# A change to a kernel

A Trainium2 kernel in raw Bass. Each change is traced through the code before it is run; then its result is given, and at the end why.

## The inputs

The reference program's inputs, by name, type and shape:

~~~text
x: float32 [8, 512, 256]
ctx_512: float32 [8, 1024, 128]
L0_attn_conv_w: float32 [256, 1, 3, 3]
L0_attn_pe_w: float32 [256, 256]
L0_attn_qkv_w: float32 [768, 256]
L0_attn_out_w: float32 [256, 256]
L0_xattn_Wk: float32 [256, 256]
L0_xattn_bk: float32 [256]
L0_xattn_Wq: float32 [256, 256]
L0_xattn_bq: float32 [256]
L0_xattn_Wv: float32 [256, 256]
L0_xattn_bv: float32 [256]
L0_xattn_Wck: float32 [128, 256]
L0_xattn_bck: float32 [256]
L0_xattn_Wcq: float32 [256, 256]
L0_xattn_bcq: float32 [256]
L0_xattn_Wcv: float32 [128, 256]
L0_xattn_bcv: float32 [256]
L0_xattn_Wp: float32 [256, 256]
L0_xattn_bp: float32 [256]
L0_ffn_signatures_raw: float32 [64, 256]
L0_ffn_knot_values: float32 [8]
L0_ffn_temperature: float32 [1]
L0_ffn_compress_w1: float32 [256, 64]
L0_ffn_compress_b1: float32 [64]
L0_ffn_compress_w2: float32 [64, 2]
L0_ffn_compress_b2: float32 [2]
L0_ffn_spline_w1: float32 [64, 2, 16]
L0_ffn_spline_b1: float32 [64, 16]
L0_ffn_spline_w2: float32 [64, 16, 1]
L0_ffn_spline_b2: float32 [64, 1]
L0_ffn_directions: float32 [64, 256]
L0_ffn_norm_gamma: float32 [256]
L0_ffn_norm_beta: float32 [256]
L0_ffn_output_scale: float32 [1]
~~~

## The kernel

This version passes the check below. Parts that the changes do not touch are left out, as marked.

~~~python
import concourse.bass as bass
from concourse import mybir
from collections import namedtuple
from contextlib import ExitStack
class Steps:
    def __init__(self, sem, per_batch, b):
        self.sem, self.per_batch, self.b, self.n = sem, per_batch, b, 0
    def mark(self, instruction):
        instruction.then_inc(self.sem, 1)
        self.n += 1
    def wait(self, engine):
        engine.wait_ge(self.sem, self.b * self.per_batch + self.n)
    def end(self):
        assert self.n == self.per_batch, (self.n, self.per_batch)
def decoder_layer(nc, x, xT, ctxT, conv_w, peT, qkT, vT, outT, Wk, bk, Wq, bq, Wv, bv, Wck, bck, Wcq, bcq,
# ... lines 16 to 22 left out
    B, S, D = x.shape
    CC, SC = ctxT.shape[1:]
    H, HD, P = 16, 16, 128
    KD = D // P
    NT = S // P
    NC = SC // P
    RH = S // H
    TILES = signatures.shape[0]
    CL, TPC = 8, TILES // 8
    NK = knots.shape[0]
    HID = cw1.shape[1]
    G = sw1.shape[2]
    SCALE = 1.0 / HD ** 0.5
    GW, GH = 32, 4
# ... lines 37 to 39 left out
    ST = CL + TILES
    T_W1 = D
# ... lines 42 to 44 left out
    TABLE = T_B2 + 1
    PARAMS = TABLE - D
    SELF, CROSS = 0, 1
    STEPS = NT + NC
# ... lines 49 to 51 left out
    ALL_STEPS = HG * STEPS
    RING, EXP_RING = 4, 4
    BURST = 4
# ... lines 55 to 78 stand in the diff
    FFN_STEPS = 70
    SIG_STEPS = 24
    ctx = ExitStack()
    with ctx:
        def sb(name, shape, dt=fp32):
            return ctx.enter_context(nc.sbuf_tensor(name, shape, dt))
        def sem(name):
            return ctx.enter_context(nc.semaphore(name))
        conv_sb = sb("conv_sb", [P, KD, 3])
        pe_sb = sb("pe_sb", [P, KD, D])
        qk_sb, v_sb = sb("qk_sb", [P, KD, 2 * D]), sb("v_sb", [P, KD, D])
        out_sb = sb("out_sb", [P, KD, D])
        wq_sb, wk_sb, wv_sb = sb("wq_sb", [P, KD, D]), sb("wk_sb", [P, KD, D]), sb("wv_sb", [P, KD, D])
        wcq_sb, wck_sb, wcv_sb = sb("wcq_sb", [P, KD, D]), sb("wck_sb", [P, D]), sb("wcv_sb", [P, D])
        wp_sb = sb("wp_sb", [P, KD, D])
# ... lines 94 to 105 left out
        cw1_sb, cb1_col = sb("cw1_sb", [P, KD, HID]), sb("cb1_col", [HID, 1])
        cw2_sb, cb2_row = sb("cw2_sb", [HID, 2]), sb("cb2_row", [P, 2])
# ... lines 108 to 114 left out
        comp = sb("comp", [P, NT, 2])[:]
# ... lines 116 to 120 left out
        x_res = sb("x_res", [P, NT, D])
        r_sb = sb("r_sb", [P, NT, D])
        y_sb = sb("y_sb", [P, NT, D])
        v_nat = sb("v_nat", [P, NT, D], bf16)
        qk_nat = sb("qk_nat", [P, NT, 2, CHUNKS, GW], bf16)
        o1T = sb("o1T", [P, KD, S], bf16)
        v1 = sb("v1", [P, H, 4, GW], bf16)
# ... lines 128 to 130 left out
        k_c = sb("k_c", [P, HG, SC])
        v_flat = sb("v_flat", [P, STEPS * H * (HD + 1) + GW - HD - 1])
        v_all = v_flat[:, 0:STEPS * H * (HD + 1)].rearrange("p (t h j) -> p t h j", t=STEPS, h=H)
# ... lines 134 to 141 stand in the diff
        masked = sb("masked", [P, GH, S], bf16)
        stats, mv = sb("stats", [P, 4, NT, 6]), sb("mv", [P, 4, NT, 2])
        ln_var, ln_r = sb("ln_var", [P, 4, NT]), sb("ln_r", [P, 4, NT])
        s1 = work[:, 0:2048].bitcast(bf16).rearrange("p (a t n) -> p a t n", a=2, t=NT)
        e1 = work[:, 2048:2048 + 1024 * E1_SLOTS].bitcast(bf16).rearrange("p (a t n) -> p a t n", a=E1_SLOTS, t=NT)
        p1T = work[:, 2048 + 1024 * E1_SLOTS:2048 + 2048 * E1_SLOTS].bitcast(bf16).rearrange("p (a t j n) -> p a t j n", a=E1_SLOTS, t=NT, j=4)
# ... lines 148 to 174 left out
        hT = sig_work[:].rearrange("p a d -> p (a d)")
        expertT = work[0:TILES, (PT_SLOTS - 1) * GH * S:(PT_SLOTS - 1) * GH * S + S]
        bank = ctx.enter_context(nc.psum_tensor("bank", [P, 8, 512], fp32))
        def bankb(i, n=1):
            return bank[:, i:i + n, :].rearrange("p a n -> p (a n)").bitcast(bf16)
        waited = {e: sem(f"waited_{n}") for n, e in (("pe", nc.tensor), ("dve", nc.vector), ("pool", nc.gpsimd), ("sp", nc.sync))}
        w_first, w_in, pad_ready = (sem(n) for n in ("w_first", "w_in", "pad_ready"))
        x_in, xn_in, ctx_in = sem("x_in"), sem("xn_in"), sem("ctx_in")
        const_ready, init_step = sem("const_ready"), sem("init_step")
        sig_tr, sig_ready = sem("sig_tr"), sem("sig_ready")
        dve_step, ffn_step = sem("dve_step"), sem("ffn_step")
        conv_step, conv_done = sem("conv_step"), sem("conv_done")
# ... lines 187 to 193 stand in the diff
        ex_mm, ex_evac, qk_cast, v_cast = (sem(n) for n in ("ex_mm", "ex_evac", "qk_cast", "v_cast"))
        x_tr, x_evac, y_tr, y_evac = (sem(n) for n in ("x_tr", "x_evac", "y_tr", "y_evac"))
        out_mm, res_done, wp_mm = sem("out_mm"), sem("res_done"), sem("wp_mm")
        ln_stats, ln_var_in, ln_rstd, ln_done = ([sem(f"{n}{k}") for k in range(4)] for n in ("ln_stats", "ln_var", "ln_rstd", "ln_done"))
        pj_mm, pj_evac = sem("pj_mm"), sem("pj_evac")
        ck_mm, ck_evac = sem("ck_mm"), sem("ck_evac")
        vj_mm, vj_evac = sem("vj_mm"), sem("vj_evac")
        slot_in, slot_out = sem("slot_in"), sem("slot_out")
# ... lines 202 to 208 stand in the diff
        out_dma = sem("out_dma")
        def own_wait(engine):
            engine.sem_inc(waited[engine], 1)
# ... lines 212 to 214 left out
        weights = [(wck_sb[:], Wck), (bck_col[:], bck), (out_sb[:], wide(outT)), (wq_sb[:], wide(Wq)), (wk_sb[:], wide(Wk)), (wv_sb[:], wide(Wv)),
# ... lines 216 to 222 left out
                   (cb1_col[:], cb1.rearrange("(p o) -> p o", o=1)), (cw2_sb[:], cw2),
                   (cb2_row[:], cb2.partition_broadcast(P)), (table[:, 0:D], directions),
# ... lines 225 to 231 left out
        PAIRS, CTX_PAIRS = (NT + NC) // 2, NC // 2
# ... lines 233 to 280 left out
        def last_exp(at):
            return max(n for n in range(FIRST_LATE, ALL_SCORES) if LATE_EXP_BANKS[(n - FIRST_LATE) % len(LATE_EXP_BANKS)] == at)
        def transposed(b, h):
            per_batch = len(range(h % E1_SLOTS, BY_DMA, E1_SLOTS))
            return (b * per_batch + h // E1_SLOTS + 1) * 16
        block = ctx.enter_context(nc.Block())
        @block.sync
        def _(sp):
            sp.sem_inc(out_dma, FIRST)
            def load_x(b):
                sp.wait_ge(conv_done, FIRST + b * KD)
# ... lines 292 to 300 stand in the diff
                    own_wait(nc.sync)
                sp.dma_start(p1T[:, h % E1_SLOTS].rearrange("p t j n -> p (t j) n"),
                             e1[:, h % E1_SLOTS].rearrange("p t n -> p (t n)"), transpose=True).then_inc(p1T_in[h % E1_SLOTS], 16)
            def load_context(b):
                sp.wait_ge(vj_mm, FIRST + b * PAIRS)
                own_wait(nc.sync)
                sp.wait_ge(ck_mm, FIRST + b * CTX_UNITS)
                own_wait(nc.sync)
                sp.dma_start(ctx_sb[:], ctxT[b]).then_inc(ctx_in, 16)
            def load_residual(b, prev):
                if prev:
                    sp.wait_ge(ln_done[1], b * NT)
                sp.dma_start(x_res[:], x[b].rearrange("(t p) d -> p t d", p=P)).then_inc(xn_in, 16)
            def store(c):
                sp.wait_ge(ln_done[3], (c + 1) * NT)
                sp.dma_start(out[c].rearrange("(t p) d -> p t d", p=P), r_sb[:]).then_inc(out_dma, 16)
# ... lines 317 to 328 left out
            for dst, src in first_weights:
                sp.dma_start(dst, src).then_inc(w_first, 16)
            load_context(0)
            for dst, src in weights:
                sp.dma_start(dst, src).then_inc(w_in, 16)
# ... lines 334 to 340 left out
            sp.wait_ge(out_dma, FIRST + 16 * B)
        @block.gpsimd
        def _(pool):
# ... lines 344 to 356 left out
            for half in range(2):
                one = one_col[:, half:half + 1]
                for g in range(GH):
                    at = GW * g + spare_row(half)
# ... lines 361 to 377 left out
            def first_values(b):
                pool.wait_ge(v_cast, (b + 1) * 2)
                own_wait(nc.gpsimd)
                for q in range(4):
                    for a in range(4):
                        src = v_nat[RH * q:RH * (q + 1), :, :].rearrange("p g (t a j) -> p g t a j", t=4, a=4)[:, :, :, a, :]
                        dst = v1[RH * a:RH * (a + 1), :, :, :].rearrange("p (g q) t j -> p g q t j", q=4)[:, :, q, :, HD * (q % 2):HD * (q % 2 + 1)]
# ... lines 385 to 387 left out
            def rstd(k, n):
                pool.wait_ge(ln_stats[k], (n + 1) * NT)
# ... lines 390 to 393 left out
            def batch(b, prev=True, ahead=True):
# ... lines 395 to 405 left out
                pool.wait_ge(o1_copied, b * KD + 1)
# ... lines 407 to 424 left out
            batch(B - 1, ahead=False)
# ... lines 426 to 428 left out
        def _(act):
            def y_features(j, dst, c):
                act.wait_ge(y_tr, c * 2 + j + 1)
                nc.scalar.copy(dst[:].rearrange("p k n -> p (k n)"), bank[:, 5:7, :].rearrange("p a n -> p (a n)")).then_inc(y_evac, 1)
            def gate_exps(c):
                act.wait_ge(route_mm, c + 1)
                nc.scalar.activation(gates.rearrange("p (t n) -> p t n", t=NT), bank[:, 7, 0:NT * ST].rearrange("p (t n) -> p t n", t=NT)[:, :, 0:CL],
                                     ACT.Exp, scale=temp[:, 2:3]).then_inc(gate_exp, 1)
            def local_exps(c):
                act.wait_ge(sel_ready, c + 1)
# ... lines 439 to 445 stand in the diff
            def first_qk(b, i):
                e = QK_AT[i]
                act.wait_ge(ex_mm, b * EXTRAS + e + 1)
                nc.scalar.copy(qk_nat[:, i, :, :, 0:HD], bank[:, EXTRA_BANKS[e], :].rearrange("p (a c j) -> p a c j", a=2, j=HD)).then_inc(qk_cast, 1)
            def first_v(b):
                for i in range(2):
                    act.wait_ge(ex_mm, b * EXTRAS + V_AT + i + 1)
                    nc.scalar.copy(v_nat[:, 2 * i:2 * i + 2, :].rearrange("p a n -> p (a n)"),
                                   bank[:, EXTRA_BANKS[V_AT + i], :]).then_inc(v_cast, 1)
            def batch(b, prev=True, ahead=True):
                uses, base, c = all_uses[prev], uses_before(b, prev), b - 1
                def exp1(h):
                    if h >= E1_SLOTS:
# ... lines 459 to 471 stand in the diff
                    n = b * (H - BY_DMA) + h - BY_DMA
                    act.wait_ge(tile_tr, n * NT + NT)
                    nc.scalar.copy(p1T[:, h % E1_SLOTS, 2:4].rearrange("p t j n -> p (t j n)"), bankb(1)).then_inc(tile_act, 1)
                def out1(k):
                    act.wait_ge(o1_mm, b * H + 8 * (k + 1))
                    nc.scalar.copy(o1T[:, k, :], bank[:, PV1_BANKS[k], :]).then_inc(o1_copied, 1)
                def features():
                    for k in range(KD):
                        act.wait_ge(x_tr, b * KD + k + 1)
                        nc.scalar.copy(featB[:, k, :], bank[:, k, :]).then_inc(x_evac, 1)
                def context_key(e):
                    u, i = e // 2, 2 * (e // 4) + e % 2
                    half = u % 2
# ... lines 485 to 492 stand in the diff
                            i = 2 * n + half
                            nc.scalar.activation(unit_dst[kind][:, i, :], bank[:, UNIT_BANKS[u], :], ACT.Identity,
                                                 bias=unit_bias[kind][:, i:i + 1], scale=live_col[:, half:half + 1]).then_inc(pj_evac, 1)
                def probabilities(s):
# ... lines 497 to 499 left out
                    for g in range(GH):
                        n = GH * s + g
                        act.wait_ge(sT_mm, b * ALL_SCORES + n + 1)
                        nc.scalar.activation(pT[:, s % PT_SLOTS, g, q0:S], exp_bank(n)[:, 0:S - q0], ACT.Exp,
                                             scale=SCALE).then_inc(pT_ready, 1)
                for h in range(H):
# ... lines 506 to 509 left out
                        out1(0)
                    if prev:
                        if h == 0:
# ... lines 513 to 542 stand in the diff
                y_features(0, featA, c)
# ... lines 544 to 556 stand in the diff
            batch(0, prev=False)
            for b in range(1, B - 2):
                batch(b)
            batch(B - 2)
            batch(B - 1, ahead=False)
            tail(B - 1)
        @block.vector
        def _(dve):
# ... lines 565 to 575 left out
            def add_position(b):
                dve.wait_ge(ex_mm, b * EXTRAS + KD)
                for k in range(KD):
                    nc.vector.tensor_tensor(xs[:, k, :], bank[:, EXTRA_BANKS[k], :], xs[:, k, :], ALU.add).then_inc(ex_evac, 1)
            def first_qk(b, *tiles):
                for i in tiles:
                    dve.wait_ge(qk_cast, b * NT + i + 1)
                    for a, dst in enumerate((q_1, k_1)):
                        nc.vector.transpose(dst[:, i, :], qk_nat[:, i, a].rearrange("p c j -> p (c j)")).then_inc(qk_ready, 1)
            def scores1(b, h):
                u = b * H + h
                for t in range(NT):
                    dve.wait_ge(s1_mm, u * NT + t + 1)
                    if h >= 2:
                        dve.wait_ge(e1_ready, (u - 2) * NT + t + 1)
                    nc.vector.tensor_scalar(s1[:, h % 2, t, :], bank[:, (NT * h + t) % A1_BANKS, :], -SCALE, None, ALU.mult, ALU.min,
                                            accum_out=neg1[:, h % 2, t:t + 1]).then_inc(s1_evac, 1)
            def ln_sums(k, n, src, steps):
# ... lines 594 to 597 left out
                for t in range(NT):
                    nc.vector.bn_aggr(mv[:, k, t, :], stats[:, k, t, :]).then_inc(ln_stats[k], 1)
                dve.wait_ge(ln_stats[k], (n + 1) * NT)
# ... lines 601 to 611 left out
            def second_residual(c, sf):
                for i in range(2):
                    dve.wait_ge(wp_mm, c * 2 + i + 1)
                    half = x_res[:, 2 * i:2 * i + 2, :].rearrange("p a n -> p (a n)")
# ... lines 616 to 678 left out
            def expert_columns(base, uses):
                use = uses["expert",]
                dve.wait_ge(slot_in, base + use + 1)
# ... lines 682 to 688 stand in the diff
                    sf.mark(ins)
                    sf.wait(dve)
                def column(i):
                    return comp[:, :, i:i + 1].broadcast_to([P, NT, G])
                dve.wait_ge(comp_done, c + 1)
                dve.wait_ge(gather_in, c + 1)
                param = bank[:, GATHER_BANKS[0], 0:NT * PARAMS].rearrange("p (t n) -> p t n", t=NT)
                w1, b1, w2, b2 = (a - D for a in (T_W1, T_B1, T_W2, T_B2))
# ... lines 697 to 706 left out
                for t in range(NT):
                    made = nc.vector.scalar_tensor_tensor(z_sb[:, t, :], bank[:, GATHER_BANKS[1 + t // 2], D * (t % 2):D * (t % 2 + 1)],
                                                          mag[:, t:t + 1], r_sb[:, t, :], ALU.mult, ALU.add)
                    if t == NT - 1:
                        made.then_inc(spline_done, 1)
# ... lines 712 to 714 left out
                dve.wait_ge(spline_done, c + 1)
# ... lines 716 to 729 left out
            def batch(b, prev=True, ahead=2):
                st = Steps(dve_step, DVE_STEPS, b)
                uses, base, c = all_uses[prev], uses_before(b, prev), b - 1
                sf = Steps(ffn_step, FFN_STEPS, c)
                def do(ins):
                    st.mark(ins)
# ... lines 736 to 755 stand in the diff
                def transposed_half(h):
                    n = b * (H - BY_DMA) + h - BY_DMA
                    dve.wait_ge(tile_tr, n * NT + 2)
                    nc.vector.tensor_copy(p1T[:, h % E1_SLOTS, 0:2].rearrange("p t j n -> p (t j n)"), bankb(0)).then_inc(tile_dve, 1)
                for h in range(H):
                    sum1(h)
# ... lines 762 to 768 stand in the diff
                    if h + 2 < H:
                        scores1(b, h + 2)
                    if prev:
                        if h == 0:
                            second_residual(c, sf)
                        if h == 1:
                            dve.wait_ge(out_dma, FIRST + (b - 1) * 16)
# ... lines 776 to 783 stand in the diff
                    cluster_gates(c, sf, 1)
                dve.wait_ge(o1_copied, b * KD + KD)
                nc.vector.tensor_copy(featA[:, 1, :].rearrange("p (r c) -> p r c", c=CHUNKS),
# ... lines 787 to 790 left out
                if ahead:
                    first_qk(b + 1, 0)
# ... lines 793 to 839 left out
                def finish(kind, i):
# ... lines 841 to 843 left out
                    y = y_sb[:, :, GH * HD * i:GH * HD * (i + 1)].rearrange("p t (g j) -> p t g j", g=GH)
                    nc.vector.reciprocal(rec[:, kind], o[:, :, :, HD]).then_inc(rec_step, 1)
                    dve.wait_ge(rec_step, b * 2 * HG + n + 1)
                    nc.vector.tensor_tensor(y if kind == SELF else y_tmp[:], o[:, :, :, 0:HD],
                                            rec[:, kind].unsqueeze(3).broadcast_to([P, NT, GH, HD]), ALU.mult).then_inc(slot_out, 1)
# ... lines 849 to 851 left out
                for m in range(LEAD):
                    if m == NT + 2:
                        put_rows(SELF, 0)
                    maxima(m)
                    if prev and m == EXPERT_LEAD:
# ... lines 857 to 862 stand in the diff
                        spline(c, sf)
                for s in range(ALL_STEPS):
# ... lines 865 to 868 left out
                    if s == LATE_STEP + 3 and ahead == 2:
# ... lines 870 to 959 left out
        def _(pe):
            for primed in (vj_mm, ck_mm):
                pe.sem_inc(primed, FIRST)
            mm = nc.tensor.matmul
            def project(dst, lhsT, rhs, tiles=KD):
                for k in range(tiles):
                    last = mm(dst, lhsT(k), rhs(k), start=(k == 0), stop=(k == tiles - 1))
                return last
# ... lines 968 to 976 left out
            def position(b, m):
                pe.wait_ge(conv_done, FIRST + b * KD + KD)
# ... lines 979 to 990 stand in the diff
                        last = project(bank[:, EXTRA_BANKS[V_AT + i], D * half:D * (half + 1)], lambda k: xs[:, k, P * t:P * (t + 1)],
                                       lambda k: v_sb[:, k, :])
                    last.then_inc(ex_mm, 1)
            def token_out(w, first_bank, done):
                for t in range(NT):
                    last = project(bank[:, first_bank + t // 2, D * (t % 2):D * (t % 2 + 1)], lambda k: featA[:, k, P * t:P * (t + 1)],
                                   lambda k: w[:, k, :])
                    if t % 2:
                        last.then_inc(done, 1)
            def to_features(src, first_bank, done):
                for t in range(NT):
                    for k in range(KD):
                        last = nc.tensor.transpose(bank[:, first_bank + k, P * t:P * (t + 1)], src[:, t, P * k:P * (k + 1)], ident[:])
                last.then_inc(done, 1)
# ... lines 1005 to 1007 left out
            def second_out(c):
                pe.wait_ge(y_evac, c * 2 + 1)
# ... lines 1010 to 1013 left out
            def route(c):
                pe.wait_ge(y_evac, c * 2 + 2)
                for t in range(NT):
                    last = project(bank[:, 7, ST * t:ST * (t + 1)], lambda k: featB[:, k, P * t:P * (t + 1)], lambda k: sigT[:, k, :])
                last.then_inc(route_mm, 1)
                project(bank[0:HID, 5, :], lambda k: cw1_sb[:, k, :], lambda k: featB[:, k, :]).then_inc(gelu_in, 1)
            def expert_columns(c, base, uses):
                dst = free_slot(c + 1, base, uses, uses["expert",])
                pe.wait_ge(expert_ready, (c + 1) * NT)
                own_wait(nc.tensor)
                for t in range(NT):
                    last = nc.tensor.transpose(dst[0:TILES, P * t:P * (t + 1)], expert[:, t, :], ident[:])
                last.then_inc(slot_in, 1)
# ... lines 1027 to 1033 stand in the diff
                pe.wait_ge(slot_out, base + uses["expert",] + 1)
                for t in range(NT):
                    mm(bank[:, params, PARAMS * t:PARAMS * (t + 1)], expertT[:, P * t:P * (t + 1)], table[:, D:TABLE], start=True, stop=True)
                for t in range(NT):
                    last = mm(bank[:, dirs[t // 2], D * (t % 2):D * (t % 2 + 1)], expertT[:, P * t:P * (t + 1)], table[:, 0:D], start=True, stop=True)
                last.then_inc(gather_in, 1)
            def first_scores(b, t):
                mm(bank[:, t, :], q_1[0:GW, 0, P * t:P * (t + 1)], k_1[0:GW, 0, :], start=True, stop=True,
                   tile_position=(0, 0)).then_inc(s1_mm, 1)
            def batch(b, prev=True, ahead=True):
                uses, base, c = all_uses[prev], uses_before(b, prev), b - 1
                def scores1(h):
                    i, rows = h // GH, slice(GW * (h % GH), GW * (h % GH + 1))
                    for t in range(NT):
                        n = NT * h + t
                        pe.wait_ge(s1_evac, b * H * NT + n - A1_BANKS + 1)
                        mm(bank[:, n % A1_BANKS, :], q_1[rows, i, P * t:P * (t + 1)], k_1[rows, i, :], start=True, stop=True,
                           tile_position=(GW * (h % GH), 0)).then_inc(s1_mm, 1)
                def pv1(h):
                    if h < BY_DMA:
                        pe.wait_ge(p1T_in[h % E1_SLOTS], transposed(b, h))
                    else:
                        n = b * (H - BY_DMA) + h - BY_DMA
                        pe.wait_ge(tile_dve, n + 1)
                        pe.wait_ge(tile_act, n + 1)
                    g = h // 2 % 4
                    for j in range(4):
                        last = mm(bank[GW * g:GW * (g + 1), PV1_BANKS[h // 8], :], v1[:, h, j, :], p1T[:, h % E1_SLOTS, :, j, :],
# ... lines 1062 to 1068 stand in the diff
                        pe.wait_ge(tile_dve, n)
                        pe.wait_ge(tile_act, n)
                    for t in range(NT):
                        pe.wait_ge(p1_dve, b * DVE_PER_BATCH + per_tile + t + 1)
                        own_wait(nc.tensor)
                        for j in range(4):
                            last = nc.tensor.transpose(bankb(t // 2)[:, 4 * P * (t % 2) + P * j:4 * P * (t % 2) + P * (j + 1)],
                                                       e1[:, h % E1_SLOTS, t, P * j:P * (j + 1)], identb[:])
                        last.then_inc(tile_tr, 1)
                def keep_clock(at, n):
                    for _ in range(n):
                        mm(bank[:, at, :], identb[:], k_1[:, 0, :], start=True, stop=True)
# ... lines 1081 to 1083 left out
                pe.wait_ge(v1_ready, b * 16 + 16)
                def values(i):
                    if i == 0:
# ... lines 1087 to 1096 stand in the diff
                        else:
                            t = 2 * (i - CTX_PAIRS) + half
                            last = project(dst, lambda k: featB[:, k, P * t:P * (t + 1)], lambda k: wv_sb[:, k, :])
                    last.then_inc(vj_mm, 1)
                def context_key(u):
                    n, half = u // 2, u % 2
# ... lines 1103 to 1109 stand in the diff
                if prev:
                    heads_to_features(c)
                for h in range(2, H):
                    scores1(h)
                    if h >= 5:
                        pv1(h - 5)
# ... lines 1116 to 1160 stand in the diff
                pe.wait_ge(vj_evac, b * PAIRS + CTX_PAIRS)
# ... lines 1162 to 1173 stand in the diff
                        last = nc.tensor.transpose(bank[:, k, P * i:P * (i + 1)], x_res[:, i, P * k:P * (k + 1)], ident[:])
                        if i == NT - 1:
                            last.then_inc(x_tr, 1)
# ... lines 1177 to 1184 stand in the diff
                        pe.wait_ge(pj_evac, b * 2 * UNITS + (4 * (i // 2) + 2 + i % 2 + 1 if kind == SELF else 2 * HG + i + 1))
                    g = (r + 2) % GH
                    dst, rows = free_slot(b, base, uses, uses["max", m, r]), slice(GW * g, GW * (g + 1))
                    if kind == SELF:
                        n = P * (u + 1)
                        mm(dst[:, 0:n], q_s[rows, i, P * u:n], k_s[rows, i, 0:n], start=True, stop=True,
                           tile_position=(GW * g, 0)).then_inc(slot_in, 1)
                    else:
                        t, half = u // 2, u % 2
                        mm(dst, q_c[rows, i, P * t:P * (t + 1)], k_c[rows, i, S * half:S * (half + 1)], start=True, stop=True,
                           tile_position=(GW * g, 0)).then_inc(slot_in, 1)
                def max_rows(kind, i):
# ... lines 1197 to 1202 left out
                    dst = free_slot(b, base, uses, uses["rows", kind, i])
                    for t in range(NT):
                        last = nc.tensor.transpose(dst[:, P * t:P * (t + 1)], top[:, t, :], ident[:])
                    last.then_inc(slot_in, 1)
                def scoresT(s, g):
                    kind, i, u = part_of(s)
                    n = GH * s + g
                    if n == 0:
                        pe.wait_ge(pj_evac, (b + 1) * 2 * UNITS)
                        pe.wait_ge(vj_evac, (b + 1) * PAIRS)
# ... lines 1213 to 1220 left out
                    dst = exp_bank(n)
# ... lines 1222 to 1229 left out
                def pv(j, steps=range(BURST)):
                    first, last_step = BURST * j + steps[0], BURST * j + steps[-1]
# ... lines 1232 to 1234 left out
                    dst = free_slot(b, base, uses, uses["pv", j]) if steps[0] == 0 else slot(uses, uses["pv", j])
                    for s in range(first, last_step + 1):
                        kind, i, u = part_of(s)
                        q0, tile = (P * u, u) if kind == SELF else (0, NT + u)
                        for g in range(GH):
                            at = tile * H * (HD + 1) + (GH * i + g) * (HD + 1)
                            last = mm(dst[GW * g:GW * (g + 1), q0:S], v_flat[:, at:at + GW], pT[:, s % PT_SLOTS, g, q0:S],
                                      start=(s % BURST == 0), stop=(s % BURST == BURST - 1), tile_position=(0, GW * g))
                    if last_step % BURST == BURST - 1:
                        last.then_inc(slot_in, 1)
                FIRST_HALF, SECOND_HALF = range(BURST // 2), range(BURST // 2, BURST)
                def o_transpose(kind, i):
                    pe.wait_ge(slot_out, base + uses["pv", bursts_of(kind, i)[-1]] + 1)
                    dst = free_slot(b, base, uses, uses["o", kind, i])
                    for t in range(NT):
# ... lines 1250 to 1278 stand in the diff
                        for r in range(n * g, n * (g + 1)):
                            scores(first + r // GH, r % GH)
                        scoresT(s, g)
# ... lines 1282 to 1300 left out
                keep_clock(5, FILLERS // 2)
                o_transpose(CROSS, HG - 1)
                keep_clock(5, FILLERS // 2)
            def tail(c):
# ... lines 1305 to 1310 left out
                compressed(c)
                expert_columns(c, base, tail_uses)
                gather(c, base, tail_uses)
# ... lines 1314 to 1323 stand in the diff
            for k in range(KD):
                last = nc.tensor.transpose(bank[:, 0, TILES * k:TILES * (k + 1)], sig_work[:, 0, P * k:P * (k + 1)],
                                           ident[0:TILES, 0:TILES])
            last.then_inc(sig_tr, 1)
# ... lines 1328 to 1335 left out
            batch(B - 1, ahead=False)
            tail(B - 1)
_OUT = ((8, 512, 256), "float32")
def kernel(**inputs):
# ... lines 1340 to 1356 left out
    for n in ("bq", "bk", "bcq", "bck"):
        bias = arrays[n].reshape(2, 2, 4, 16).transpose(2, 1, 3, 0)
# ... lines 1359 to 1364 left out
~~~

## The check

Each version is built for the chip and then run in the instruction-level simulator with its race detector on. The run must end, and the outputs must be finite and agree with the reference within bounds. A version can fail by a data race, a semaphore race, a deadlock, NaN or inf, wrong values, a read of memory that it has not written, or a refusal by the build. The simulator fills memory that was never written with NaN and refuses most reads of bytes that still belong to an earlier tile.

## Change 1, to the kernel above

~~~diff
--- before.py
+++ after.py
@@ -55,24 +55,26 @@
     BURSTS = STEPS // BURST
     CHUNKS = 16
     EXTRAS = KD + NT + 2
-    EXTRA_BANKS = (4, 7, 2, 5, 7, 3, 6, 7)
-    QK_AT, V_AT = (2, 5, 6, 7), 3
-    DVE_TILES = 3
+    EXTRA_BANKS = (7, 6, 7, 6, 2, 5, 7, 3)
+    QK_AT, V_AT = (2, 3, 4, 7), 5
     A1_BANKS, E1_SLOTS = 4, 5
     FILLERS = 8
     BY_DMA = H - 2
-    DVE_PER_BATCH, ACT_PER_BATCH = BY_DMA * DVE_TILES + (H - BY_DMA) * NT, BY_DMA * (NT - DVE_TILES)
+    ACT_NORMS = [h < BY_DMA and h not in (9, 11, 13) for h in range(H)]
+    DVE_TILES = [NT - a for a in ACT_NORMS]
+    DVE_PER_BATCH, ACT_PER_BATCH = sum(DVE_TILES), sum(ACT_NORMS)
     PV1_BANKS = (4, 6)
     FFN_USES = 1
     USES = ALL_SCORES + (4 + BURSTS) * HG + FFN_USES
     EXPERT_LEAD, GATHER_LEAD, SPLINE_LEAD = 1, 2, 3
-    GATHER_BANKS, VALUES_LEAD = (4, 5, 6), (1, 3)
+    GATHER_BANKS, COMP_AT = (4, 5, 6), NT * PARAMS
+    VALUES_LEAD, VALUES_BANKS = (1, 5), (7, 6)
     HALVES_FROM = 9
     LATE_STEP = 37
     LATE_BANKS, LATE_EXP_BANKS = (6, 7), (4, 5, 0, 1, 2, 3)
     LATE_RING = len(LATE_BANKS)
     UNITS, CTX_UNITS = 3 * HG // 2, HG
-    UNIT_BANKS = (4, 5, 4, 5, 6, 7)
+    UNIT_BANKS = (4, 5, 6, 7, 4, 5)
     PT_SLOTS = 6
     FIRST = 1
     DVE_STEPS = 5
@@ -134,8 +136,8 @@
         o_rows = featA
         work = sb("work", [P, PT_SLOTS * GH * S])
         y_tmp = sb("y_tmp", [P, NT, GH, HD])
-        neg1, denb1 = sb("neg1", [P, 2, NT], bf16), sb("denb1", [P, 2, NT], bf16)
-        den1, rden1 = sb("den1", [P, 2, NT]), sb("rden1", [P, 2, NT])
+        neg1, den1 = sb("neg1", [P, 2, NT], bf16), sb("den1", [P, 2, NT], bf16)
+        rden1 = sb("rden1", [P, 2, NT])
         top_s, top_c = sb("top_s", [P, 2, NT, P]), sb("top_c", [P, 2, NT, P])
         top_half = sb("top_half", [P, 2, GH, NT, 2])
         rec = sb("rec", [P, 2, NT, GH])
@@ -187,7 +189,7 @@
         v1_ready = sem("v1_ready")
         s1_mm, s1_evac, e1_ready = sem("s1_mm"), sem("s1_evac"), sem("e1_ready")
         qk_ready = sem("qk_ready")
-        den_step, rden_ready, p1_dve, p1_act = (sem(n) for n in ("den_step", "rden_ready", "p1_dve", "p1_act"))
+        rden_ready, p1_dve, p1_act = (sem(n) for n in ("rden_ready", "p1_dve", "p1_act"))
         p1T_in = [sem(f"p1T_in{i}") for i in range(E1_SLOTS)]
         tile_tr, tile_dve, tile_act = sem("tile_tr"), sem("tile_dve"), sem("tile_act")
         o1_mm, o1_copied, tok_ready = sem("o1_mm"), sem("o1_copied"), sem("tok_ready")
@@ -202,7 +204,7 @@
         cross_top = sem("cross_top")
         sT_mm, pT_ready, causal_done = sem("sT_mm"), sem("pT_ready"), sem("causal_done")
         rec_step, y_done = sem("rec_step"), sem("y_done")
-        route_mm, gelu_in, gelu_done = sem("route_mm"), sem("gelu_in"), sem("gelu_done")
+        route_mm, gelu_in, hidden_in, gelu_done = sem("route_mm"), sem("gelu_in"), sem("hidden_in"), sem("gelu_done")
         comp_mm, comp_b, comp_done, gate_exp, sel_ready = sem("comp_mm"), sem("comp_b"), sem("comp_done"), sem("gate_exp"), sem("sel_ready")
         expert_ready, tiles_in = sem("expert_ready"), sem("tiles_in")
         gather_in, param_read, spline_done = sem("gather_in"), sem("param_read"), sem("spline_done")
@@ -292,9 +294,9 @@
                 for k in range(KD):
                     sp.dma_start(xT_pad[:, k, 1:S + 1], xT[b, k * P:(k + 1) * P, :]).then_inc(x_in, 16)
             def transpose1(b, h):
-                sp.wait_ge(p1_dve, b * DVE_PER_BATCH + (h + 1) * DVE_TILES)
+                sp.wait_ge(p1_dve, b * DVE_PER_BATCH + sum(DVE_TILES[:h + 1]))
                 own_wait(nc.sync)
-                sp.wait_ge(p1_act, b * ACT_PER_BATCH + (h + 1) * (NT - DVE_TILES))
+                sp.wait_ge(p1_act, b * ACT_PER_BATCH + sum(ACT_NORMS[:h + 1]))
                 own_wait(nc.sync)
                 if h >= E1_SLOTS:
                     sp.wait_ge(o1_mm, b * H + h - E1_SLOTS + 1)
@@ -439,7 +441,10 @@
                 nc.scalar.activation(gates, gates, ACT.Exp, scale=temp[:, 2:3]).then_inc(gate_exp, 1)
             def hidden(c):
                 act.wait_ge(gelu_in, c + 1)
-                nc.scalar.activation(hT, bank[0:HID, 5, :], ACT.Gelu, bias=cb1_col[:, 0:1], scale=1.0).then_inc(gelu_done, 1)
+                nc.scalar.copy(hT, bank[0:HID, 5, :]).then_inc(hidden_in, 1)
+            def gelu(c):
+                act.wait_ge(hidden_in, c + 1)
+                nc.scalar.activation(hT, hT, ACT.Gelu, bias=cb1_col[:, 0:1], scale=1.0).then_inc(gelu_done, 1)
             def compress(c):
                 act.wait_ge(comp_b, c + 1)
                 nc.scalar.activation(comp, comp, ACT.Tanh).then_inc(comp_done, 1)
@@ -459,13 +464,14 @@
                         act.wait_ge(p1T_in[h % E1_SLOTS], transposed(b, h - E1_SLOTS))
                     for t in range(NT):
                         act.wait_ge(s1_evac, (b * H + h) * NT + t + 1)
-                        nc.scalar.activation(e1[:, h % E1_SLOTS, t, :], s1[:, h % 2, t, :], ACT.Exp, bias=neg1[:, h % 2, t:t + 1],
-                                             scale=-1.0, accum_out=den1[:, h % 2, t:t + 1]).then_inc(e1_ready, 1)
+                        with nc.allow_low_precision(reason="the sum is rounded to bf16 as in the reference"):
+                            nc.scalar.activation(e1[:, h % E1_SLOTS, t, :], s1[:, h % 2, t, :], ACT.Exp, bias=neg1[:, h % 2, t:t + 1],
+                                                 scale=-1.0, accum_out=den1[:, h % 2, t:t + 1]).then_inc(e1_ready, 1)
                 def norm1(h):
                     if h >= BY_DMA:
                         return
                     act.wait_ge(rden_ready, b * H + h + 1)
-                    for t in range(DVE_TILES, NT):
+                    for t in range(DVE_TILES[h], NT):
                         e = e1[:, h % E1_SLOTS, t, :]
                         nc.scalar.activation(e, e, ACT.Copy, scale=rden1[:, h % 2, t:t + 1]).then_inc(p1_act, 1)
                 def transposed_half(h):
@@ -485,8 +491,8 @@
                     act.wait_ge(ck_mm, FIRST + b * CTX_UNITS + u + 1)
                     nc.scalar.activation(k_c[:, i, S * half:S * (half + 1)], bank[:, 5, :], ACT.Identity,
                                          bias=bck_col[:, i:i + 1], scale=live_col[:, i % 2:i % 2 + 1]).then_inc(ck_evac, 1)
-                def units(first, end):
-                    for u in range(first, end):
+                def units(*which):
+                    for u in which:
                         kind, n = unit_of[u]
                         act.wait_ge(pj_mm, b * UNITS + u + 1)
                         for half in range(2):
@@ -513,30 +519,33 @@
                             y_features(0, featA, c)
                         if h == 4:
                             y_features(1, featB, c)
-                        if h == 5:
+                        if h == 6:
                             gate_exps(c)
-                        if h == 6:
                             hidden(c)
-                        if h == 9:
-                            compress(c)
+                    if ahead and h == 5:
+                        first_qk(b + 1, 0)
+                    if ahead and h == 7:
+                        first_qk(b + 1, 1)
                     if 0 <= h - 8 < 2 * CTX_UNITS:
                         context_key(h - 8)
                 for h in range(BY_DMA, H):
                     transposed_half(h)
                 out1(1)
                 if ahead:
-                    first_qk(b + 1, 0)
+                    first_qk(b + 1, 2)
                 if prev:
                     local_exps(c)
                 if ahead:
                     first_v(b + 1)
-                    first_qk(b + 1, 1)
+                    first_qk(b + 1, 3)
                 features()
-                units(0, 2)
-                if ahead:
-                    first_qk(b + 1, 2)
-                    first_qk(b + 1, 3)
-                units(2, UNITS)
+                units(0, 1, 2)
+                if prev:
+                    gelu(c)
+                units(3)
+                if prev:
+                    compress(c)
+                units(4, 5)
                 for s in range(ALL_STEPS):
                     probabilities(s)
             def tail(c):
@@ -544,13 +553,14 @@
                 y_features(1, featB, c)
                 gate_exps(c)
                 hidden(c)
+                gelu(c)
                 compress(c)
                 local_exps(c)
             act.wait_ge(pad_ready, 3)
-            first_qk(0, 0)
+            for i in range(NT - 1):
+                first_qk(0, i)
             first_v(0)
-            for i in range(1, NT):
-                first_qk(0, i)
+            first_qk(0, NT - 1)
             act.wait_ge(w_in, W_IN)
             act.wait_ge(const_ready, 1)
             act.wait_ge(sig_ready, SIG_STEPS)
@@ -682,7 +692,7 @@
                 nc.vector.tensor_copy(expertT, slot(uses, use)[0:TILES, :]).then_inc(slot_out, 1)
             def compressed(c):
                 dve.wait_ge(comp_mm, c + 1)
-                nc.vector.tensor_tensor(comp, bank[:, 5, 0:2 * NT].rearrange("p (t i) -> p t i", t=NT),
+                nc.vector.tensor_tensor(comp, bank[:, GATHER_BANKS[0], COMP_AT:COMP_AT + 2 * NT].rearrange("p (t i) -> p t i", t=NT),
                                         cb2_row[:].unsqueeze(1).broadcast_to([P, NT, 2]), ALU.add).then_inc(comp_b, 1)
             def spline(c, sf):
                 def do(ins):
@@ -736,20 +746,19 @@
                     st.wait(dve)
                 def sum1(h):
                     dve.wait_ge(e1_ready, (b * H + h + 1) * NT)
-                    nc.vector.tensor_copy(denb1[:, h % 2, :], den1[:, h % 2, :]).then_inc(den_step, 1)
-                    dve.wait_ge(den_step, b * H + h + 1)
                     if h >= 2:
-                        dve.wait_ge(p1_act, b * ACT_PER_BATCH + (h - 1) * (NT - DVE_TILES))
-                    nc.vector.reciprocal(rden1[:, h % 2, :], denb1[:, h % 2, :]).then_inc(rden_ready, 1)
+                        dve.wait_ge(p1_act, b * ACT_PER_BATCH + sum(ACT_NORMS[:h - 1]))
+                    nc.vector.reciprocal(rden1[:, h % 2, :], den1[:, h % 2, :]).then_inc(rden_ready, 1)
                 def norm1(h):
                     dve.wait_ge(rden_ready, b * H + h + 1)
-                    for t in range(DVE_TILES if h < BY_DMA else NT):
+                    for t in range(DVE_TILES[h]):
                         e = e1[:, h % E1_SLOTS, t, :]
                         nc.vector.tensor_scalar(e, e, rden1[:, h % 2, t:t + 1], None, ALU.mult).then_inc(p1_dve, 1)
                 def values(i):
                     dve.wait_ge(vj_mm, FIRST + b * PAIRS + i + 1)
                     row, t = (bcv_row, NT + 2 * i) if i < CTX_PAIRS else (bv_row, 2 * (i - CTX_PAIRS))
-                    nc.vector.tensor_tensor(v_all[:, t:t + 2, :, 0:HD], bank[:, 7, :].rearrange("p (t h j) -> p t h j", t=2, h=H),
+                    at = 7 if i < CTX_PAIRS else VALUES_BANKS[i - CTX_PAIRS]
+                    nc.vector.tensor_tensor(v_all[:, t:t + 2, :, 0:HD], bank[:, at, :].rearrange("p (t h j) -> p t h j", t=2, h=H),
                                             row[:].rearrange("p (h j) -> p h j", h=H).unsqueeze(1).broadcast_to([P, 2, H, HD]),
                                             ALU.add).then_inc(vj_evac, 1)
                 scores1(b, 1)
@@ -762,7 +771,7 @@
                     norm1(h)
                     if prev and h == BY_DMA:
                         cluster_gates(c, sf, 0)
-                    if ahead and h == H - 1:
+                    if ahead and h == 3:
                         add_position(b + 1)
                     if h >= BY_DMA:
                         transposed_half(h)
@@ -776,8 +785,6 @@
                             second_norm(c)
                         if h == 6:
                             router_scores(c)
-                        if h == 7:
-                            compressed(c)
                     if h in (7, 9, 11, 13):
                         values((h - 7) // 2)
                 if prev:
@@ -857,6 +864,8 @@
                         expert_columns(base, uses)
                     if ahead and m in (0, 1):
                         first_qk(b + 1, 2 + m)
+                    if prev and m == SPLINE_LEAD:
+                        compressed(c)
                     if m in VALUES_LEAD:
                         values(CTX_PAIRS + VALUES_LEAD.index(m))
                     if prev and m == SPLINE_LEAD:
@@ -979,12 +988,11 @@
                 project(bank[:, EXTRA_BANKS[m], :], lambda k: pe_sb[:, k, P * m:P * (m + 1)],
                         lambda k: xs[:, k, :]).then_inc(ex_mm, 1)
             def first_qk(b, i):
-                if i < 2:
+                if i == 0:
                     pe.wait_ge(ex_evac, (b + 1) * KD)
-                if i == 3:
-                    pe.wait_ge(v_cast, (b + 1) * 2)
                 project(bank[:, EXTRA_BANKS[QK_AT[i]], :], lambda k: xs[:, k, P * i:P * (i + 1)], lambda k: qk_sb[:, k, :]).then_inc(ex_mm, 1)
             def first_v(b):
+                pe.wait_ge(qk_cast, b * NT + 1)
                 for i in range(2):
                     for half in range(2):
                         t = 2 * i + half
@@ -1027,7 +1035,7 @@
             def compressed(c):
                 pe.wait_ge(gelu_done, c + 1)
                 for t in range(NT):
-                    last = mm(bank[:, 5, 2 * t:2 * t + 2], hT[:, P * t:P * (t + 1)], cw2_sb[:], start=True, stop=True)
+                    last = mm(bank[:, GATHER_BANKS[0], COMP_AT + 2 * t:COMP_AT + 2 * t + 2], hT[:, P * t:P * (t + 1)], cw2_sb[:], start=True, stop=True)
                 last.then_inc(comp_mm, 1)
             def gather(c, base, uses):
                 params, *dirs = GATHER_BANKS
@@ -1062,7 +1070,7 @@
                                   start=(h % 2 == 0 and j == 0), stop=(h % 2 == 1 and j == 3), tile_position=(0, GW * g))
                     last.then_inc(o1_mm, 1)
                 def transpose_tiles(h):
-                    n, per_tile = b * (H - BY_DMA) + h - BY_DMA, BY_DMA * DVE_TILES + (h - BY_DMA) * NT
+                    n, per_tile = b * (H - BY_DMA) + h - BY_DMA, sum(DVE_TILES[:h])
                     if h == BY_DMA:
                         pe.wait_ge(s1_evac, (b + 1) * H * NT)
                     else:
@@ -1087,10 +1095,16 @@
                         pe.wait_ge(ctx_in, b * 16 + 16)
                         if prev:
                             pe.wait_ge(tiles_in, b)
+                        if ahead:
+                            pe.wait_ge(qk_cast, (b + 1) * NT + 1)
                     else:
                         pe.wait_ge(vj_evac, b * PAIRS + i)
+                    if i == CTX_PAIRS + 1:
+                        pe.wait_ge(pj_evac, b * 2 * UNITS + 6)
+                        if prev:
+                            pe.wait_ge(spline_done, b)
                     for half in range(2):
-                        dst = bank[:, 7, D * half:D * (half + 1)]
+                        dst = bank[:, 7 if i < CTX_PAIRS else VALUES_BANKS[i - CTX_PAIRS], D * half:D * (half + 1)]
                         if i < CTX_PAIRS:
                             t = 2 * i + half
                             last = mm(dst, ctx_sb[:, P * t:P * (t + 1)], wcv_sb[:], start=True, stop=True)
@@ -1103,7 +1117,7 @@
                     if u > 0:
                         pe.wait_ge(ck_evac, b * 2 * CTX_UNITS + 2 * u)
                     elif prev:
-                        pe.wait_ge(comp_b, b)
+                        pe.wait_ge(hidden_in, b)
                     mm(bank[:, 5, :], wck_sb[:, P * n:P * (n + 1)], ctx_sb[:, S * half:S * (half + 1)],
                        start=True, stop=True).then_inc(ck_mm, 1)
                 scores1(1)
@@ -1116,45 +1130,53 @@
                     if prev:
                         if h == 2:
                             second_out(c)
+                        if ahead and h == 4:
+                            pe.wait_ge(ln_stats[1], b * NT)
                         if h == 5:
+                            if ahead:
+                                pe.wait_ge(ex_evac, (b + 1) * KD)
                             tokens_to_features(c)
                         if h == 6:
+                            if ahead:
+                                pe.wait_ge(qk_cast, (b + 1) * NT + 1)
                             route(c)
-                        if h == 8:
-                            compressed(c)
+                    if ahead and h in (3, 4):
+                        position(b + 1, h - 3)
+                    if ahead and h == 5:
+                        first_qk(b + 1, 0)
+                    if ahead and h == 7:
+                        if prev:
+                            pe.wait_ge(y_evac, b * 2)
+                        first_qk(b + 1, 1)
                     if h in (8, 10, 12, 14):
                         values((h - 8) // 2)
                     if h in (9, 11, 13, 15):
                         context_key((h - 9) // 2)
-                    if h < 13:
-                        keep_clock(7 if h < 6 else 6, FILLERS if h < 8 else FILLERS // 2)
+                    if ahead and h == 9:
+                        pe.wait_ge(qk_cast, (b + 1) * NT + 2)
+                    if 9 <= h < 13:
+                        keep_clock(6, 4 if h % 2 else 2)
                 def unit(u):
                     kind, n = unit_of[u]
                     w = unit_w[kind]
                     if u == 1 and ahead:
                         pe.wait_ge(v_cast, (b + 2) * 2)
-                    if u in (2, 3):
-                        pe.wait_ge(pj_evac, b * 2 * UNITS + 2 * (u - 1))
-                    if prev and u == 2:
+                    if u == 3:
+                        pe.wait_ge(vj_evac, b * PAIRS + CTX_PAIRS + 1)
+                    if u in (4, 5):
+                        pe.wait_ge(pj_evac, b * 2 * UNITS + 2 * (u - 3))
+                    if prev and u == 4:
                         pe.wait_ge(param_read, b)
-                    if prev and u in (3, 4):
+                    if prev and u == 5:
                         pe.wait_ge(spline_done, b)
-                    if u == 5:
-                        pe.wait_ge(vj_evac, (b + 1) * PAIRS)
                     for k in range(KD):
                         if u == 0:
                             pe.wait_ge(x_evac, b * KD + k + 1)
                         last = mm(bank[:, UNIT_BANKS[u], :], w[:, k, P * n:P * (n + 1)], featB[:, k, :], start=(k == 0), stop=(k == KD - 1))
                     last.then_inc(pj_mm, 1)
-                if ahead:
-                    pe.wait_ge(o1_copied, b * KD + 1)
-                    position(b + 1, 0)
                 pv1(H - 5)
                 pv1(H - 4)
                 transpose_tiles(H - 2)
-                if ahead:
-                    pe.wait_ge(vj_evac, b * PAIRS + CTX_PAIRS)
-                    position(b + 1, 1)
                 pv1(H - 3)
                 transpose_tiles(H - 1)
                 pe.wait_ge(ck_evac, (b + 1) * 2 * CTX_UNITS)
@@ -1162,12 +1184,12 @@
                 pv1(H - 2)
                 pv1(H - 1)
                 if ahead:
-                    first_qk(b + 1, 0)
+                    first_qk(b + 1, 2)
                 pe.wait_ge(tok_ready, (b + 1) * KD)
                 token_out(out_sb, 0, out_mm)
                 if ahead:
                     first_v(b + 1)
-                    first_qk(b + 1, 1)
+                    first_qk(b + 1, 3)
                 for i in range(NT):
                     pe.wait_ge(ln_done[0], b * NT + i + 1)
                     for k in range(KD):
@@ -1177,8 +1199,6 @@
                 pe.wait_ge(o1_copied, (b + 1) * KD)
                 unit(0)
                 unit(1)
-                if ahead:
-                    first_qk(b + 1, 2)
                 def scores(m, r):
                     kind, i, u = part_of(m)
                     if r == 0 and u == 0:
@@ -1250,29 +1270,27 @@
                         last = nc.tensor.transpose(dst[:, P * t:P * (t + 1)], o_rows[:, kind, P * t:P * (t + 1)], ident[:])
                     last.then_inc(slot_in, 1)
                 if ahead:
-                    pe.wait_ge(qk_cast, (b + 1) * NT + 2)
+                    pe.wait_ge(qk_cast, (b + 2) * NT)
                 for m in range(LEAD):
                     if m == NT + 2:
                         max_rows(SELF, 0)
                     for r in range(GH):
                         scores(m, r)
-                    if ahead and m == 0:
-                        first_qk(b + 1, 3)
+                    if m == 0:
+                        unit(2)
                     if prev and m == EXPERT_LEAD:
                         expert_columns(c, base, uses)
                     if prev and m == GATHER_LEAD:
-                        pe.wait_ge(pj_evac, b * 2 * UNITS + 4)
-                        if ahead:
-                            pe.wait_ge(qk_cast, (b + 1) * NT + 3)
+                        pe.wait_ge(pj_evac, b * 2 * UNITS + 6)
                         gather(c, base, uses)
+                    if prev and m == SPLINE_LEAD:
+                        compressed(c)
+                    if m in (3, 4):
+                        unit(m)
+                    if m == 5:
+                        unit(5)
                     if m in VALUES_LEAD:
-                        if ahead:
-                            pe.wait_ge(qk_cast, (b + 2) * NT)
                         values(CTX_PAIRS + VALUES_LEAD.index(m))
-                    if m >= 4:
-                        unit(2 * m - 6 if m < 6 else 5)
-                    if m == 4:
-                        unit(3)
                 for s in range(ALL_STEPS):
                     first, n = maxima_before(s), maxima_before(s + 1) - maxima_before(s)
                     for g in range(GH):
@@ -1314,10 +1332,10 @@
             pe.wait_ge(w_first, W_FIRST)
             for m in range(KD):
                 position(0, m)
-            first_qk(0, 0)
+            for i in range(NT - 1):
+                first_qk(0, i)
             first_v(0)
-            for i in range(1, NT):
-                first_qk(0, i)
+            first_qk(0, NT - 1)
             pe.wait_ge(const_ready, 1)
             pe.wait_ge(w_in, W_IN)
             pe.wait_ge(sig_ready, 5)
~~~

### Trace

**Step 1. Inventory, in diff order.**
- Constants: EXTRA_BANKS=(7,6,7,6,2,5,7,3), QK_AT=(2,3,4,7), V_AT=5. DVE_TILES and ACT_NORMS become per-head lists. COMP_AT, VALUES_LEAD=(1,5), VALUES_BANKS=(7,6), UNIT_BANKS=(4,5,6,7,4,5).
- Buffers: den1 becomes bf16, denb1 goes.
- Semaphores: den_step goes, hidden_in comes.
- sp: transpose1 thresholds.
- ACT: hidden is split into copy and gelu; exp1 writes a bf16 accumulator; norm1 bounds; `units(*which)`; the order of casts, gelu and compress; tail; prologue.
- DVE: compressed reads bank 4; sum1 loses its cast; norm1 bounds; values bank; add_position at h=3; compressed at m=3.
- PE: first_qk/first_v waits, comp in bank 4, transpose_tiles count, values waits, context_key wait, position and first_qk inside the head loop, keep_clock, unit waits, lead loop order.

**Step 2. Order of ex_mm.** PE emits position 0, 1, qk0, qk1, qk2, v, v, qk3 in the prologue and in a batch. The indices are 0,1,2,3,4,5,6,7, matching QK_AT and V_AT. ACT casts in the same order: h=5, h=7, then qk2, v, qk3. Thresholds `b * EXTRAS + e + 1` match.

**Step 3. Norm counts.** ACT_NORMS is 1 for h<14 except 9, 11, 13, so ACT gives 11 and DVE gives 11·3+3·4+2·4=53 per batch. For h=0 transpose1 waits 3 and 1. For h=9 it waits 9·3+4=31 on DVE and 9 on ACT; ACT's loop `range(4, 4)` adds nothing. For h=13 it waits 45 and 11. transpose_tiles(14) starts at `sum(DVE_TILES[:14])`=45. sum1(h) waits for the ACT norms of heads 0..h-2. All agree.

**Step 4. bf16 den1.** Can exp1(h+2) overwrite den1[h%2] before sum1(h) reads it? exp1(h+2) waits for s1_evac of that head, which DVE issues after norm1(h), and norm1(h) waits `rden_ready`, raised by the reciprocal that reads den1. This closes it. The reciprocal has a bf16 SBUF input and an fp32 output; the removed tensor_copy rounded the same value. The accumulator is inside `allow_low_precision`.

**Step 5. Position in bank 7 at PE h=3, bank 6 at h=4.** Bank 7 was already written by `keep_clock(7 ...)` from h=2 in the old loop, so nothing live is there. Bank 6 may hold second_out's result; `pe.wait_ge(ln_stats[1], b * NT)` at h=4 follows DVE's sums over the residual that consumed it. For b=0, bank 7 last held v and bank 6 held qk1; `v1_ready` follows v_cast through Pool, and those two casts come after qk1 on ACT's strict FIFO. The qk_ready waits before scores are not printed.

**Step 6. Does h=3/4/5 form a cycle?** DVE h=3 runs sum1(3), norm1(3), add_position. It needs PE position at h=4, which follows scores1(4) and ln_stats[1]. The norm must already finish before PE h=6 in the old code, since tokens_to_features at h=5 needs it. PE h=5 then waits ex_evac, supplied by DVE h=3. ACT h=4 waits y_tr from PE h=5; from ACT, DVE h=3 needs e1_ready of head 3 and the norms of heads 0 and 1, already given. ACT h=5 casts qk0, and PE h=6 waits that cast before route overwrites bank 7. No cycle. conv_done for b+1 is also needed; its writer is left out, though DVE's `ahead == 2` late step fits work for b+2.

**Step 7. Bank 7, 6 and 5 afterwards.** qk0 in bank 7 follows ex_evac. qk1 in bank 6 at h=7 follows `y_evac, b * 2`. values(0) in bank 7 waits tiles_in and qk_cast+1. gate_exps moved one head later, so its read of bank 7 must be covered: router_scores' body is not printed, but it and gate_exps read one bank from two engines, and values(0) already relied on tiles_in alone. context_key(0) writes bank 5 after `hidden_in, b`, the copy that reads it. keep_clock(6) starts at h=9 after qk_cast+2; pv1(8) enters bank 6 at h=13.

**Step 8. Removed vj_evac wait.** The one before position(b+1, 1) goes. Does first_v write bank 7 under DVE's values(3)? No: `pe.wait_ge(vj_evac, b * PAIRS + CTX_PAIRS)` still stands before pv1(H-2). Bank 5 follows the ck_evac wait. qk2 and qk3 in banks 2 and 3 follow the `s1_evac, (b + 1) * H * NT` wait; token_out uses 0 and 1. Before ring slots, PE waits `qk_cast, (b + 2) * NT`. The prologue's first scores into banks 2 and 3 have left-out waits.

**Step 9. hT.** The copy writes hT, gelu waits hidden_in and rewrites it in place, PE waits gelu_done. The next copy follows compress, which waited comp_b, which followed comp_mm, so PE's read is over. Other aliases of sig_work are not printed.

**Step 10. Lead loop.** The old schedule puts units 2..5 in m=4..6, so LEAD is 7. New: unit 2 at m=0 (bank 6, after o1_copied), 3 at m=3, 4 at m=4, 5 at m=5. gather at m=2 waits pj_evac 6, covering units 0..2 in banks 4, 5, 6. Then compressed at m=3 needs gelu_done, after ACT's unit 2. unit(3) waits vj_evac+1, from DVE m=1. ACT then evacuates unit 3 and waits comp_b; DVE gives comp_b before spline, which waits comp_done. param_read frees bank 4 for unit 4, spline_done frees bank 5 for unit 5. values(5) in bank 6 waits pj_evac 6 and spline_done. scores(4) needs only pj_evac 4 and slots freed through DVE m=3. No cycle.

**Step 11. Comp in bank 4.** Columns COMP_AT..+7 lie after the parameters, disjoint. start=True clears bits, not data, as the Trainium skill's PSUM page states, so the parameters survive. Does DVE read parameters while PE writes comp? DVE reads them in spline, after comp_done, which follows comp_mm. unit(4) follows param_read. PARAMS' value is not printed; the eight columns need NT·PARAMS+8 ≤ 512.

**Step 12. Tail.** gelu precedes compress. PE compressed now shares bank 4 with gather's parameters; formerly it shared bank 5 with gather's directions, also behind `slot_out`. DVE's order there is left out, but the conflict to be excluded is the same.

**Step 13. Weighing.** No printed line yields a fault. The riskiest new access is position(b+1, 1) into bank 6 at h=4, closed by the ln_stats[1] wait; next is the comp/parameter sharing of bank 4, closed by comp_done. Remaining doubt sits in unprinted waits of the prologue, conv and router_scores. The forecast is a pass.

Verdict before the run: it passes the check (chance of passing: 77 in 100).

### Result

The version failed with a data race.

~~~text
PsumBankConflict: PSUM bank conflict (core 0): DVE READ(bank) and the earlier PE WRITE(bank) both use PSUM bank 6, partitions 0-31, and nothing orders them: the earlier instruction is PE instruction #964 and engine DVE is only synchronized with PE instructions through #950.
Prior Instruction I-17319 :  PE Matmult out=[dt.float32@bank_set+3328:[[4096, 128], [1, 128]]] in=[dt.float32@ident_set:[[128, 128], [1, 128]], dt.float32@r_sb_set+640:[[1024, 128], [1, 128]]] start_tensor_calc=True stop_tensor_calc=True is_transpose=True tile_size=(128, 128) tile_position=(0, 0) 
Current Instruction I-8103 : DVE TensorTensor out=[dt.float32@xs_set+512:[[1024, 128], [1, 512]]] in=[dt.float32@bank_set+3072:[[4096, 128], [1, 512]], dt.float32@xs_set+512:[[1024, 128], [1, 512]]] op=AluOpType.add  update:S[ex_evac]++1
~~~

## Trying a fix

DVE's TensorTensor is `add_position` with k=1: `xs_set+512`, and bank offset 3072 = 6·512. PE #964 is a transpose from `r_sb_set+640`, t=2, k=1, to 3328 = bank 6, column 256, so it is likely `tokens_to_features(c)` at PE h=5. Batch b's DVE loop adds the positions of batch b+1. The prologue gives `ex_evac` KD, and batch b brings it to (b+2)·KD. The wait which the change put before `tokens_to_features(c)` asks for (b+1)·KD, a count reached one batch earlier. The transposes may therefore overwrite the position result while DVE still reads it. The following `first_qk(b + 1, 0)` asks for (b+2)·KD, but too late. The repair raises the early wait to that count. The added `qk_cast`, `v_cast` and `y_evac` thresholds recount correctly.

~~~diff
--- before.py
+++ after.py
@@ -1135,5 +1135,5 @@
                         if h == 5:
                             if ahead:
-                                pe.wait_ge(ex_evac, (b + 1) * KD)
+                                pe.wait_ge(ex_evac, (b + 2) * KD)
                             tokens_to_features(c)
                         if h == 6:
~~~

PE now holds the transposes until both additions of batch b+1 have read banks 7 and 6. DVE issues them at h=3, needing both positions, which PE issues by h=4, and earlier heads' exps, so no cycle shows. The same wait already stood a few instructions later in `first_qk`. The risk is a second fault hidden behind the race, in the moved bank 7 reads, the bank 4 sharing or unprinted waits. A pass is likelier than not. Chance of passing: 77 in 100.

The patched version passed the check.

The run confirms that the threshold was the fault behind the message, and no second fault showed in the check; the patched version was not run on a chip. The patch cures the fault and keeps all of the change. The overlap of the transposes with the additions, which it gives up, was the race. One slip: the change added no `v_cast` wait. `pe.wait_ge(v_cast, (b + 2) * 2)` stood before, and its count is right.

## Why change 1 failed

A wait for a count that an earlier batch has already supplied does not hold PE for this batch's additions. Before the change the positions used banks 4 and 7 after the head loop, so these transposes could not meet them. A chip would be exposed too: by the Trainium skill's PSUM page, a TensorE write meeting a VectorE read in one bank and quadrant raises a collision and mostly spoils the read.

The trace in hindsight. Step 6 went wrong: "PE h=5 then waits ex_evac, supplied by DVE h=3". It looked at the wait only for a cycle and took its supplier from its place in the loop; the value was never counted. Step 3 had counted the norm semaphores this way, but `ex_evac` got no such count.

The printed code held the contrast. `first_qk(b, i)` waits `(b + 1) * KD` for its own batch b and is called with b+1; the inline wait uses the same expression with b unshifted. The first trip with `prev` is b=1: the wait asks for 2·KD, already supplied by the additions for batches 0 and 1, while the addition for batch 2 brings 3·KD.

Step 5 checked what was in bank 6 before the position matmul, but no step checked the transposes, which write bank 6 next. Step 7's "qk0 in bank 7 follows ex_evac" is true, yet that wait stands after the transposes. Step 13 therefore named an access that was covered and missed the next one in the same bank. Its "No printed line yields a fault" was false, since the short threshold is a printed line of the diff.

To carry over. When work for batch b+1 is moved into batch b's loop, compute each new wait's threshold in numbers and compare it with the count that the instruction to be waited for brings: a value that the previous batch has already reached does not wait for work added in this one. For each bank given a new use, check the next writer as well as the previous reader.
